# A change to a kernel

A Trainium2 kernel in raw Bass. Each change is traced through the code before it is run; then its result is given, and at the end why.

## The inputs

From the reference program:

~~~python
kernel_name = 'mk_macaron_d1_jaxref_r8_bceeae'
_drawn_inputs = setup_inputs
def setup_inputs(seed: int=0):
    np.random.seed(seed)
    _w = jnp.asarray
    def _L0_attn_setup():
        import jax, jax.numpy as jnp
        import numpy as np
        B, S, E, H = (2, 256, 128, 16)
        D = E // H
        key = jax.random.key(seed)
        ks = jax.random.split(key, 5)
        return {'hidden_states': jax.random.normal(ks[0], (B, S, E), dtype=jnp.float32), 'c_attn_w': jax.random.normal(ks[1], (E, 3 * E), dtype=jnp.float32) * 0.02, 'c_attn_b': jax.random.normal(ks[2], (3 * E,), dtype=jnp.float32) * 0.02, 'c_proj_w': jax.random.normal(ks[3], (E, E), dtype=jnp.float32) * 0.02, 'c_proj_b': jax.random.normal(ks[4], (E,), dtype=jnp.float32) * 0.02}
    _L0_attn_in = _L0_attn_setup()
    def _L0_ffn_setup():
        import jax, jax.numpy as jnp
        import numpy as np
        H, I, E_ROUTED, TOP_K = (128, 352, 7, 2)
        B, S = (4, 256)
        def _expert(h, g, u, d):
            return jnp.einsum('...i,hi->...h', jax.nn.silu(h @ g.T) * (h @ u.T), d)
        key = jax.random.key(seed)
        ks = jax.random.split(key, 10)
        sc = 0.02
        return {'x': jax.random.normal(ks[0], (B, S, H), dtype=jnp.float32), 'sg': jax.random.normal(ks[1], (I, H), dtype=jnp.float32) * sc, 'su': jax.random.normal(ks[2], (I, H), dtype=jnp.float32) * sc, 'sd': jax.random.normal(ks[3], (H, I), dtype=jnp.float32) * sc, 'rg': jax.random.normal(ks[4], (E_ROUTED, I, H), dtype=jnp.float32) * sc, 'ru': jax.random.normal(ks[5], (E_ROUTED, I, H), dtype=jnp.float32) * sc, 'rd': jax.random.normal(ks[6], (E_ROUTED, H, I), dtype=jnp.float32) * sc, 'wr': jax.random.normal(ks[7], (E_ROUTED, H), dtype=jnp.float32) * sc, 'rb': jnp.zeros((E_ROUTED,), dtype=jnp.float32)}
    _L0_ffn_in = _L0_ffn_setup()
    _d = {'L0_attn_hidden_states': _L0_attn_in['hidden_states'], 'L0_attn_c_attn_w': _L0_attn_in['c_attn_w'], 'L0_attn_c_attn_b': _L0_attn_in['c_attn_b'], 'L0_attn_c_proj_w': _L0_attn_in['c_proj_w'], 'L0_attn_c_proj_b': _L0_attn_in['c_proj_b'], 'L0_ffn_sg': _L0_ffn_in['sg'], 'L0_ffn_su': _L0_ffn_in['su'], 'L0_ffn_sd': _L0_ffn_in['sd'], 'L0_ffn_rg': _L0_ffn_in['rg'], 'L0_ffn_ru': _L0_ffn_in['ru'], 'L0_ffn_rd': _L0_ffn_in['rd'], 'L0_ffn_wr': _L0_ffn_in['wr'], 'L0_ffn_rb': _L0_ffn_in['rb']}
    _x0 = _d['L0_attn_hidden_states']
    _d['L0_attn_hidden_states'] = jax.random.normal(jax.random.fold_in(jax.random.key(seed), 1), (2, 1024, 128), dtype=_x0.dtype)
    del _x0
    return _d
def setup_inputs(seed=0):
    import zlib
    import numpy as np
    out = dict(_drawn_inputs(seed))
    spreads = {'L0_ffn_rb': (0.0, 0.8)}
    factors = {'L0_attn_c_attn_w': 8.0,
     'L0_attn_c_attn_b': 8.0,
     'L0_attn_c_proj_w': 8.0,
     'L0_attn_c_proj_b': 2.77,
     'L0_ffn_sg': 5.527,
     'L0_ffn_su': 5.253,
     'L0_ffn_sd': 5.278,
     'L0_ffn_rg': 8.0,
     'L0_ffn_ru': 8.0,
     'L0_ffn_rd': 8.0,
     'L0_ffn_wr': 8.0}
    for name, (base, spread) in spreads.items():
        noise = np.random.default_rng([zlib.crc32(name.encode()), seed]).standard_normal(out[name].shape)
        drawn = base * np.exp(spread * noise) if base else spread * noise
        out[name] = jnp.asarray(drawn.astype(out[name].dtype))
    for name, factor in factors.items():
        out[name] = (out[name] * factor).astype(out[name].dtype)
    return out
~~~

## The kernel

This version passes the check below. Parts that the changes do not touch are left out, as marked.

~~~python
from contextlib import ExitStack
import numpy as np
import concourse.bass as bass
from concourse import mybir
F32 = mybir.dt.float32
F32R = mybir.dt.float32r
BF16 = mybir.dt.bfloat16
ALU = mybir.AluOpType
ACT = mybir.ActivationFunctionType
AX = mybir.AxisListType
P = 128
BATCH, SEQ, EMB = 2, 1024, 128
# ... lines 13 to 38 left out
WHOLE = -(-(SEQ * 2 - ROUTED * (P - 1)) // P)
LISTS = [(0, WHOLE), (WHOLE, NJ - WHOLE)]
FIRST = (2 * SEQ + ROUTED * (P - 1)) // P
SEGS = 2 * ROUTED
REGION = TOKENS + P
EXTRA = NJ - 2 * TOKENS // P
SORTED = ROUTED * REGION + (EXTRA + 1) * P
FILLS = 2
BATCHES = [(0, 2), (2, 4), (6, 4), (10, 2), (12, 2)] + [(j, 4) for j in range(14, NJ, 4)]
assert sum(n for _, n in BATCHES) == NJ and {WHOLE, FIRST} <= {j for j, _ in BATCHES}
BATCH_OF = [b for b, (_, n) in enumerate(BATCHES) for _ in range(n)]
BEFORE = (TT, 11)
JOBS = [[("s", t) for t in range(b)] + [("r", j) for j in range(NJ)] + [("s", t) for t in range(b, TT)]
        for b in BEFORE]
NQ = NJ + TT
def shared_done(f, c):
    return max(q + 1 for q, (kind, t) in enumerate(JOBS[f]) if kind == "s" and t // TPC == c)
def n_bank(k, c):
    return (N_BANKS, MID_N_BANK, LATE_N_BANK)[k][c]
ONE_AT = (13, 9)
ONE_AT_AGAIN = (46, NQ)
ONE_UP = (NQ, NQ)
def at_bank(f, q):
    return AT_BANKS[q % 2 if ONE_AT[f] <= q < ONE_AT_AGAIN[f] else 0]
def up_bank(f, q):
    return q % 2 if q < ONE_UP[f] else 0
def batch_at(f, step):
    for b, (j, _) in enumerate(BATCHES):
        if step == BEFORE[f] + j - min(2 if f else max(b, 1), 1 if j == WHOLE else 2):
            return b
    return None
# ... lines 70 to 77 stand in the diff
ID, CODE = EMB, EMB + 1
def ring_count(f, ring, j):
    return 16 * (f * len(range(j % ring, NJ, ring)) + j // ring + 1)
HEAD_ROWS = P // 4
def maxima():
    whole = [[(i, 0, TPC)] for i in range(TPC, KT)]
    diagonal = [[(3, 0, 4)], [(7, 4, 4)], [(2, 0, 3)], [(6, 4, 3)], [(1, 0, 2), (5, 4, 2)], [(0, 0, 1), (4, 4, 1)]]
    kinds = whole + diagonal
    return [(kinds[k], j) for k in MAX_ORDER for j in range(4)]
MAX_ORDER = (1, 2, 0, 3, 6, 7, 8, 4, 5, 9)
MAXES = maxima()
NMAX = len(MAXES)
PER_HEAD = 2
def masked(n):
    i, k0, nb = MAXES[n][0][0]
    return k0 + nb == i + 1
PRODUCTS = [(0, 0), (1, 0), (3, 0), (2, 0)] + [(0, 1), (1, 1), (2, 1), (3, 1), (4, 1), (5, 1), (7, 1), (6, 1)]
NPV = len(PRODUCTS)
HALF_DONE = [TPC, NPV]
def query_range(kt, half):
    return max(kt * P, half * CHUNK), (half + 1) * CHUNK
def width(kt, half):
    q0, q1 = query_range(kt, half)
    return q1 - q0
STRIPS = [[0], [1, 2], [3], [4], [5], [6], [7], [8], [9, 10], [11]]
STRIP_OF = [w for w, products in enumerate(STRIPS) for _ in products]
UNITS = [(w, j) for w in range(len(STRIPS)) for j in range(4)]
NU = len(UNITS)
DIAGONAL = [PRODUCTS.index((kt, kt // TPC)) for kt in range(KT)]
MASK_ORDER = sorted(range(KT), key=lambda kt: DIAGONAL[kt])
def strip_width(w):
    return sum(width(*PRODUCTS[n]) for n in STRIPS[w])
def units_for(n):
    return 4 * (STRIP_OF[n] + 1)
PROBS = 4 * CHUNK
WIDE = [w for w in range(len(STRIPS)) if strip_width(w) == CHUNK]
NARROW = [w for w in range(len(STRIPS)) if strip_width(w) < CHUNK]
def freed_by(w):
    at, among, ring = (WIDE.index(w), WIDE, PROBS // CHUNK) if w in WIDE else (NARROW.index(w), NARROW, len(NARROW))
    before = among[(at - ring) % len(among)]
    return STRIPS[before][-1] + 1 - (NPV if at < ring else 0)
NARROW_WIDTH = CHUNK // 2
FREED_BY = [freed_by(w) for w in range(len(STRIPS))]
AHEAD = 12
LEAD = 22
MT_LATER = 3
OUT_AT = (10, 24)
def ring_of_body(nxt, nxt2):
    a = [("max", 1, n) for n in range(LEAD, NMAX)] if nxt else []
    b = [("max", 2, n) for n in range(LEAD)] if nxt2 else []
    ring = a[:OUT_AT[0]] + [("out", -1, 1)] + a[OUT_AT[0]:] + b[:MT_LATER]
    if nxt:
        ring += [("mrow", 1, 0), ("mrow", 1, 1)]
    ring += b[MT_LATER:]
    ring.insert(min(len(ring), OUT_AT[1]), ("out", 0, 0))
    return ring
RING_PROLOGUE = [("max", 0, n) for n in range(NMAX)] + [("max", 1, 0), ("mrow", 0, 0), ("mrow", 0, 1)] + \
                [("max", 1, n) for n in range(1, LEAD)]
LOOPED = GROUPS - 2
# ... lines 137 to 143 stand in the diff
def count(p, u, each, more):
    return p * (3 * each) + (u * each + more)
def loads(p, u, d):
    return p + ((u + d) // 3 + 1)
G_BANK, U_BANK, Y_BANK, Z_BANK, R_BANK = (0, 2), (1, 3), 4, 6, 7
AT_BANKS = (5, 7)
N_BANKS = (5, 4, 6, 6)
RING, SLOTS, O_BANK, END_BANK = (2, 5, 7, 3), (0, 1, 4), 6, 5
MID_N_BANK, Q_BANK, V_BANK = (7, 6, 0, 1), (7, 6, 6, 4), (6, 4, 0, 1)
WEIGHTS = [(w, slice(0, 1)) for w in ("g", "u")] + \
          [(w, slice(x0, x1)) for w in ("g", "u") for x0, x1 in ((1, 4), (4, EXPERTS))]
SHARED_WEIGHTS = 2
ROUTED_WEIGHTS = list(range(SHARED_WEIGHTS, len(WEIGHTS)))
RING_LAST = RING0[LAST] + RINGN * (GROUPS - 1)
EARLY_BANKS = [RING[(RING_LAST + k) % len(RING)] for k in range(3)]
PT_BANK = [EARLY_BANKS[0], EARLY_BANKS[1], 6, 7]
PM_BANK = [EARLY_BANKS[0], EARLY_BANKS[1], 6, 7]
LATE_N_BANK = [EARLY_BANKS[2], EARLY_BANKS[1], 7, 6]
R_BANKS = [[R_BANK, R_BANK], [EARLY_BANKS[0], R_BANK]]
N_CONST = 6
N_CONST2 = 6
N_SPARES = 4
N_GIVEN = 6
N_NAT = 13
N_SMALL, N_BIAS = 3, 5
N_CONST_DMA = 3
class Chip:
    pass
def place_memory(K, ctx):
    def sem(name):
        return ctx.enter_context(K.nc.semaphore(name))
    def sb(name, shape, dt=F32, scope=ctx):
        return scope.enter_context(K.nc.sbuf_tensor(name, shape, dt))
    K.z_dram = [K.nc.dram_tensor(f"z_rows{f}", (SORTED, ROW), F32, kind="Internal").ap() for f in range(2)]
    K.y_dram = [K.nc.dram_tensor(f"y_rows{f}", (SPARES + 2 * TOKENS, EMB), F32, kind="Internal").ap() for f in range(2)]
    K.q_dram = K.nc.dram_tensor("q_stack", (GROUPS * 4, 32, SEQ), F32, kind="Internal").ap()
    K.k_dram = K.nc.dram_tensor("k_stack", (GROUPS * 4, 32, SEQ), F32, kind="Internal").ap()
    K.out_tiles = K.result.rearrange("b (t p) e -> p (b t) e", p=P)
    K.x = sb("x", [P, TT, EMB])
    with ExitStack() as s:
        K.wall = sb("wall", [P, EXPERTS * WCOLS], F32R, scope=s)
    K.wall_f = sb("wall_f", [P, EXPERTS * WCOLS])
    K.small = {}
    for w in ("q", "v", "p"):
        for part in ("h", "l"):
            K.small[w + part] = sb(f"w{w}_{part}", [P, EMB], F32R)
    K.rw = sb("rw", [P, 2 * NGATE], F32R)
    K.ident = sb("ident", [P, P])
    K.ident_b = sb("ident_b", [P, P], BF16)
    K.mask_b = sb("mask_b", [P, P], BF16)
    K.b_q = sb("b_q", [P, 1])
    K.b_k = sb("b_k", [P, 1])
    K.b_qk = sb("b_qk", [P, 1])
    K.b_v = sb("b_v", [P, EMB])
    K.b_p = sb("b_p", [P, EMB])
    K.rb_row = sb("rb_row", [P, NGATE])
    K.rank = sb("rank", [P, NGATE])
    K.rank_i = sb("rank_i", [P, NGATE], mybir.dt.int32)
    K.lane_i = sb("lane_i", [P, 1], mybir.dt.int32)
    K.lane = sb("lane", [P, 1])
    K.stats = sb("stats", [P, NCH, TPC, 6])
    K.mv = sb("mv", [P, NCH, TPC, 2])
    K.var_e = sb("var_e", [P, NCH, TPC])
    K.half_neg = sb("half_neg", [P, TPC])
    K.rstd = sb("rstd", [P, NCH, TPC])
    K.mr_neg = sb("mr_neg", [P, NCH, TPC])
    K.z0 = sb("z0", [P, TPC, EMB])
    K.before_b = sb("before_b", [P, P], BF16)
    K.ones_b = sb("ones_b", [P, P], BF16)
    K.tile0 = sb("tile0", [P, NJ])
    K.ids = sb("ids", [P, TT])
    K.again = sb("again", [P, NGATE, TT])
    K.zero = sb("zero", [P, ROW])
    K.w = sb("w", [P, 2, TT])
    K.region = sb("region", [P, NGATE])
    K.spare = sb("spare", [P, NJ])
    K.rows_at = sb("rows_at", [P, NJ], mybir.dt.int32)
    K.d_run = sb("d_run", [P, NGATE * TT])
    K.d_cnt = sb("d_cnt", [P, N_CNT, NGATE])
    K.d_used = sb("d_used", [P, 1 + NGATE])
    K.pad_at = sb("pad_at", [P, ROUTED], mybir.dt.int32)
    K.to_row = sb("to_row", [P, NJ], mybir.dt.int32)
    K.slots = sb("slots", [P, SPAN], mybir.dt.int32)
    K.e_row = sb("e_row", [P, NJ])
    K.id_row = sb("id_row", [P, NJ])
    K.w_at = sb("w_at", [P, NJ], mybir.dt.int32)
# ... lines 230 to 291 left out
        K.zrow[1] = sb("zrow_late", [P, TT, ROW], scope=s)
    zrows = [[rows[:, c * TPC:(c + 1) * TPC, 0:EMB] for c in range(NCH)] for rows in K.zrow]
    K.z = [zrows[0], [K.z0[:, :, :], z1[:, :, :]] * 2, zrows[1]]
# ... lines 295 to 297 left out
    K.yc = [(yc0, yc1)[c // 2][:, c % 2] for c in range(NCH)]
# ... lines 299 to 305 left out
    K.q_f, K.q_h, K.q_l = ([early_q[:, c % 2, :] if c < 2 else late_q[:, c % 2, :] for c in range(NCH)]
                           for early_q, late_q in ((q_f0, q_f1), (q_h0, q_h1), (q_l0, q_l1)))
    with ExitStack() as s:
        K.o_all = sb("o_all", [P, GROUPS + 1, KT, 32], scope=s)
        K.probs = sb("probs", [P, 4 * PROBS], scope=s)
        K.vg = sb("vg", [P, KT, 4, 32], scope=s)
        K.queries = [None, None, sb("queries2", [P, SEQ], F32R, scope=s)]
        K.ot = sb("ot", [P, 2, CHUNK], scope=s)
        K.queries[0] = sb("queries0", [P, SEQ], F32R, scope=s)
        K.v_all = sb("v_all", [P, GROUPS, KT, 32], scope=s)
        K.queries[1] = sb("queries1", [P, SEQ], F32R, scope=s)
        K.rsum = sb("rsum", [P, 16, 1], scope=s)
        K.mxp = sb("mxp", [P, 4, KT, PER_HEAD], scope=s)
        K.nmax = sb("nmax", [P, 4, KT], scope=s)
        K.mm_hl = sb("mm_hl", [P, 2, 4, KT], F32R, scope=s)
        K.m_rows = sb("m_rows", [64, P], F32R, scope=s)
    K.psum = ctx.enter_context(K.nc.psum_tensor("psum", [P, 8, CHUNK], F32))
    K.ld = {n: sem(f"ld_{n}") for n in ("shared", "g", "u", "d", "small", "bias", "const", "out")}
    K.ld_x = [sem(f"ld_x{c}") for c in range(3)]
    K.passed = sem("passed")
    K.consts = sem("consts")
    K.w_hi, K.w_lo, K.w_lo_shared = sem("w_hi"), sem("w_lo"), sem("w_lo_shared")
    K.sw_hi, K.sw_lo = sem("sw_hi"), sem("sw_lo")
    K.padded, K.blank, K.padded0 = sem("padded"), sem("blank"), sem("act_padded")
    K.wiped, K.ranked = sem("wiped"), sem("ranked")
    K.NS = [{n: sem(f"n{k}_{n}") for n in
                  ("mv", "rstd", "mr", "z", "tr", "hi", "lo")} for k in range(3)]
    K.RS = {n: sem(f"r_{n}") for n in ROUTE_STEPS}
    K.FF = [{n: sem(f"f{k}_{n}") for n in
                 ("up", "silu", "act", "tr", "at", "down", "yev", "ids", "zt", "zhi", "zlo", "mix", "weighted")} for k in range(2)]
    K.z_sc = [sem(f"z_sc{h}") for h in range(2)]
    K.spares, K.given = sem("spares"), sem("given")
    K.numbered, K.rows_known = sem("numbered"), sem("rows_known")
    K.blank_rows = [sem(f"blank_rows{f}") for f in range(2)]
    K.z_ld = [sem(f"z_ld{b}") for b in range(len(BATCHES))]
    K.y_st = [sem(f"y_st{v}") for v in range(RING_Y)]
    K.y_ld = [sem(f"y_ld{c}") for c in range(NCH)]
    K.consts2 = sem("consts2")
    K.rested, K.rests = sem("rested"), 0
    K.A = {n: sem(f"a_{n}") for n in
            ("qk", "q", "qf", "qh", "ql", "v", "vev", "vb",
             "ring", "taken", "mm", "sp", "ex", "mk", "pv", "oev", "vg", "ready", "nm", "rs", "og", "otr", "oh", "ol", "op", "bp", "xup")}
    K.q_st = [sem(f"q_st{c}") for c in range(NCH)]
    K.q_first = sem("q_first")
    K.k_st = [sem(f"k_st{c}") for c in range(NCH)]
    K.ld_k = [sem(f"ld_k{u}") for u in range(3)]
    K.ld_r = [sem(f"ld_r{u}") for u in range(3)]
# ... lines 353 to 356 left out
def bank(K, n):
    return K.psum[:, n, :]
# ... lines 359 to 366 left out
def norm_sums_dve(K, k, c):
    e, v = K.nc.vector, norm_place(k, c)
    if k == 1:
        e.wait_ge(K.FF[0]["mix"], 2 * (c + 1))
# ... lines 371 to 443 left out
def logits_pe(K, f, k, c):
# ... lines 445 to 450 left out
    if f == 0 and c == 2:
        e.wait_ge(K.RS["slot"], routed(0, 0, "slot", 1))
# ... lines 453 to 458 left out
ROUTE_STEPS = {"log": NCH, "biased": 1, "step": 12, "apart": 1, "tanh": 1, "w": 2, "pos": 1, "cnt": 13, "slot": 5, "at": 8}
# ... lines 460 to 477 left out
    e.tensor_tensor(r_log, r_log, logits[:, :, NGATE:], ALU.add).then_inc(s["step"], 1)
# ... lines 479 to 490 left out
        e.tensor_reduce(r_m, r_log, AX.X, ALU.max).then_inc(s["step"], 1)
        return
    e.wait_ge(s["step"], routed(f, h, "step", 2))
    e.tensor_tensor(r_c, r_log, wide_of(r_m), ALU.is_equal).then_inc(s["step"], 1)
    e.wait_ge(s["step"], routed(f, h, "step", 3))
    e.tensor_tensor(r_c, r_c, rank, ALU.mult).then_inc(s["step"], 1)
    e.wait_ge(s["step"], routed(f, h, "step", 4))
    e.tensor_reduce(code, r_c, AX.X, ALU.max).then_inc(s["step"], 1)
    e.wait_ge(s["step"], routed(f, h, "step", 5))
    e.tensor_tensor(sel[:, 0], r_c, wide_of(code), ALU.is_equal).then_inc(s["step"], 1)
# ... lines 501 to 546 left out
def slots_dve(K, f, h, run, first):
# ... lines 548 to 550 left out
    e.tensor_tensor(pos, run, before, ALU.add).then_inc(s["slot"], 1)
    e.wait_ge(s["slot"], routed(f, h, "slot", 1))
    e.tensor_tensor(pos, pos, first.unsqueeze(2).to_broadcast([P, NGATE, TT]), ALU.add).then_inc(s["slot"], 1)
    e.wait_ge(s["slot"], routed(f, h, "slot", 2))
    e.tensor_tensor(pos, pos, chosen(K, f, h).rearrange("p r t e -> p e (r t)"), ALU.mult).then_inc(s["slot"], 1)
    e.wait_ge(s["slot"], routed(f, h, "slot", 3))
    e.tensor_reduce(K.d_slot[:, :], pos.rearrange("p e g -> p g e"), AX.X, ALU.add).then_inc(s["slot"], 1)
    e.wait_ge(s["slot"], routed(f, h, "slot", 4))
    e.tensor_copy(K.slots[:, :].rearrange("p (r t) -> p r t", t=TT)[:, :, t0:t1],
                  K.d_slot[:, :].rearrange("p (r t) -> p r t", t=HALF)).then_inc(s["slot"], 1)
# ... lines 561 to 664 left out
def up_pe(K, f, q, base):
# ... lines 666 to 679 left out
    if f == 1 and q == 0:
        e.wait_ge(K.RS["slot"], routed(f, 0, "slot", 1))
# ... lines 682 to 689 left out
def act_tr_pe(K, f, q):
# ... lines 691 to 699 left out
    if q == ONE_AT[f]:
        e.wait_ge(K.RS["slot"], routed(f, 1, "slot", 1))
    for _ in range(TR_AWAKE.get((f, q), 0)):
        busy_pe(K, bank(K, at_bank(f, q)))
# ... lines 704 to 708 left out
def down_pe(K, f, q, base):
# ... lines 710 to 716 left out
    for k in range(3):
        ins = e.matmul(bank(K, Y_BANK)[:, 0:EMB], K.at[:, q % 2, k * P:(k + 1) * P], weight(K.wall_f, base, DN + k * EMB, EMB),
# ... lines 719 to 722 left out
def rows_tr_pe(K, f, b):
    e, s = K.nc.tensor, K.FF[f]
    if f == 0 and b == 0:
        e.wait_ge(K.w_lo, len(ROUTED_WEIGHTS))
    if b:
        e.wait_ge(s["zlo"], b)
    j0, n = BATCHES[b]
    if batch_late(f, b):
        for _ in range(ROWS_AWAKE[f]):
            busy_pe(K, bank(K, Z_BANK))
    e.wait_ge(K.z_ld[b], rows_loaded(f, b))
    for j in range(j0, j0 + n):
        ins = e.transpose(bank(K, Z_BANK)[:, (j - j0) * P:(j - j0 + 1) * P], rows_of(K, slice(j, j + 1))[:, 0, 0:EMB], K.ident[:, :])
    ins.then_inc(s["zt"], 1)
def load_place(K, f, j):
    if j in (0, WHOLE):
        K.nc.tensor.wait_ge(K.RS["at"], routed(f, 0 if j == 0 else 1, "at", 8))
    _, got = K.nc.values_load_multi_w_load_instructions(
        K.w_at[0:1, j:j + 1], engines=(mybir.EngineType.PE,), min_val=0, max_val=(ROUTED - 1) * WCOLS,
        skip_runtime_bounds_check_because="the number of a routed expert times a constant")
    return got[0]
def ffn_pe(K, f):
    e, bases = K.nc.tensor, {}
    for step in range(NQ + 2):
        if f == 0 and step == 0:
            e.wait_ge(K.w_lo_shared, SHARED_WEIGHTS)
        for what, c in (FRONT_PE if f == 0 else TAIL_PE).get(step, ()):
            late_pe(K, f, what, c)
        b = batch_at(f, step)
        if b is not None and not batch_late(f, b):
            rows_tr_pe(K, f, b)
        if step < NQ:
# ... lines 755 to 761 stand in the diff
            late_pe(K, f, what, c)
        if 0 <= step - 1 < NQ:
            act_tr_pe(K, f, step - 1)
        if step >= 2 and (f, step - 2) != (1, LAST_ROUTED):
            down_pe(K, f, step - 2, bases.get(step - 2, 0))
        if (f, step - 1) == (1, LAST_ROUTED):
            down_pe(K, f, step - 1, bases[step - 1])
        if batch_late(f, b):
            rows_tr_pe(K, f, b)
def silu_of(K, f, q):
    return K.v_all[:, 0:2, :, :].rearrange("p g t m -> p (g t m)")[:, 0:HID] if (f, q) == (1, 0) else K.silu[:, q % 2, :]
def silu_act(K, f, q):
    e, s = K.nc.scalar, K.FF[f]
    e.wait_ge(s["up"], q + 1)
    e.activation(silu_of(K, f, q), bank(K, G_BANK[up_bank(f, q)])[:, 0:HID], ACT.Silu).then_inc(s["silu"], 1)
def at_act(K, f, q):
    e, s = K.nc.scalar, K.FF[f]
    e.wait_ge(s["tr"], q + 1)
    if q >= 2:
        e.wait_ge(s["down"], q - 1)
    e.copy(K.at[:, q % 2, :], bank(K, at_bank(f, q))[:, 0:ACOLS]).then_inc(s["at"], 1)
def rows_hi_act(K, f, b):
    e, s = K.nc.scalar, K.FF[f]
    j0, n = BATCHES[b]
    e.wait_ge(s["zt"], b + 1)
    if b >= 2:
        e.wait_ge(s["up"], BEFORE[f] + BATCHES[b - 1][0])
    e.copy(K.zs_h[:, b % 2, 0:n * P], bank(K, Z_BANK)[:, 0:n * P]).then_inc(s["zhi"], 1)
def ffn_act(K, f):
    for step in range(NQ + 1):
        for what, c in TAIL_ACT.get(step, ()) if f == 1 else ():
# ... lines 793 to 826 left out
def rows_lo_dve(K, f, b):
# ... lines 828 to 830 left out
    e.tensor_tensor(K.zs_l[:, b % 2, 0:n], bank(K, Z_BANK)[:, 0:n], K.zs_h[:, b % 2, 0:n].bitcast(F32), ALU.subtract)\
     .then_inc(s["zlo"], 1)
def yev_dve(K, f, q):
# ... lines 834 to 836 left out
    if kind == "r":
        if n >= RING_Y:
            e.wait_ge(K.y_st[n % RING_Y], ring_count(f, RING_Y, n - RING_Y))
        e.tensor_copy(K.ys[:, n % RING_Y, :], bank(K, Y_BANK)[:, 0:EMB]).then_inc(s["yev"], 1)
    else:
        e.scalar_tensor_tensor(K.x[:, n, :], bank(K, Y_BANK)[:, 0:EMB], 0.5, K.x[:, n, :], ALU.mult, ALU.add).then_inc(s["yev"], 1)
def mix_dve(K, f, c):
# ... lines 844 to 852 left out
    ins.then_inc(s["mix"], 1)
def mix_rest_dve(K, f, c):
    e, s = K.nc.vector, K.FF[f]
    x = K.x[:, c * TPC:(c + 1) * TPC, :]
    e.wait_ge(s["mix"], 2 * c + 1)
    e.wait_ge(s["weighted"], c + 1)
    e.tensor_tensor(x, x, K.yc[c][:, 1, :, :], ALU.add).then_inc(s["mix"], 1)
# ... lines 860 to 867 left out
def last_mix_dve(K, c, r):
# ... lines 869 to 872 left out
    if c == 2 and r == 1:
        e.wait_ge(s["mix"], 2 * c + 1)
# ... lines 875 to 877 left out
    ins.then_inc(s["mix"], 1)
# ... lines 879 to 886 left out
def last_sum_dve(K, c, r):
    e, x = K.nc.vector, K.x[:, c * TPC:(c + 1) * TPC, :]
    e.wait_ge(K.FF[1]["mix"], 2 * c + 1)
    e.wait_ge(K.FF[1]["weighted"], c)
    e.tensor_tensor(x, x, K.yc[c][:, r, :, :], ALU.add).then_inc(K.FF[1]["mix"], 1)
# ... lines 892 to 900 left out
def add_both_pool(K, c):
    e, x = K.nc.gpsimd, K.x[:, c * TPC:(c + 1) * TPC, :]
    e.wait_ge(K.FF[0]["yev"], shared_done(0, c))
    for r in range(2):
        e.wait_ge(K.ranked, 2 * (c - 2) + r + 1)
        if r == 1:
            e.wait_ge(K.FF[0]["mix"], 2 * c + 1)
        e.tensor_tensor(x, x, K.yc[c][:, r, :, :], ALU.add).then_inc(K.FF[0]["mix"], 1)
# ... lines 909 to 913 left out
def ffn_dve(K, f):
    for step in range(NQ + 2):
# ... lines 916 to 932 left out
        for what, c in BEHIND_DVE[f].get(step, ()):
# ... lines 934 to 957 left out
def sort_part_pool(K, f, h, first=0, last=SPAN):
    e, (t0, t1) = K.nc.gpsimd, PARTS[h]
    if first == 0:
# ... lines 961 to 964 left out
        e.wait_ge(K.RS["slot"], routed(f, h, "slot", 5))
# ... lines 966 to 988 left out
def rows_load_sp(K, f):
    e, known = K.nc.sync, []
    for b, (j0, n) in enumerate(BATCHES):
# ... lines 992 to 1011 left out
        for j, row in zip(range(j0, j0 + n), rows):
# ... lines 1013 to 1031 left out
def store_out(K, c):
    K.nc.sync.wait_ge(K.FF[1]["mix"], 2 * (c + 1))
# ... lines 1034 to 1061 left out
def blank_part_sp(K, p, u):
    flat = K.z_dram[1].rearrange("r c -> (r c)").rearrange("(a g n) -> a g n", a=FILLS * LOOPED, g=GROUPS * 4)
    zeros = K.q_dram[:, 0:8, :].rearrange("g r t -> g (r t)")[:, 0:flat.shape[2]]
    for k in range(FILLS):
        K.nc.sync.dma_start(flat[at(count(p, u, FILLS, k), 1)].rearrange("a g n -> (a g) n"), zeros)\
         .then_inc(K.blank_rows[1], 16)
def start_act(K):
    e = K.nc.scalar
    e.dma_start(K.nat_attn[:, :], K.attn_w).then_inc(K.ld["small"], 16)
    e.dma_start(K.nat_proj[:, :], K.proj_w).then_inc(K.ld["small"], 16)
    e.wait_ge(K.padded, 2)
    e.dma_start(K.nat_route[:, 0:ROUTED], K.route_w).then_inc(K.ld["small"], 16)
# ... lines 1074 to 1133 left out
def wipe_pool(K, u, part):
    e, n = K.nc.gpsimd, SEQ // 2
    if (u, part) == (0, 0):
        e.wait_ge(K.w_lo, len(ROUTED_WEIGHTS))
# ... lines 1138 to 1141 left out
def query_weights_pe(K):
    e = K.nc.tensor
    e.wait_ge(K.ld["small"], 16 * N_SMALL)
# ... lines 1145 to 1150 left out
def router_weights_act(K):
    e = K.nc.scalar
    e.wait_ge(K.ld["small"], 16 * N_SMALL)
    e.wait_ge(K.padded, 1)
    e.copy(K.rw[:, 0:NGATE], K.nat_route[:, :]).then_inc(K.sw_hi, 1)
def small_weights_act(K):
    e = K.nc.scalar
    for w, src in small_sources(K):
        e.copy(K.small[w + "h"][:, :], src).then_inc(K.sw_hi, 1)
def query_weights_act(K):
    e = K.nc.scalar
    e.wait_ge(K.A["qk"], 1)
    e.copy(K.small["qh"][:, :], bank(K, AT_BANKS[0])[:, 0:EMB]).then_inc(K.sw_hi, 1)
# ... lines 1164 to 1170 left out
def weights_hi_act(K, m):
    e, w = K.nc.scalar, WEIGHTS[m][0]
    src, hi, _ = weights_of(K, m)
    if m < SHARED_WEIGHTS:
        e.wait_ge(K.ld["shared"], 16 * 3)
    else:
        e.wait_ge(K.ld[w], 16)
    e.copy(hi, src).then_inc(K.w_hi, 1)
# ... lines 1179 to 1182 left out
def weights_lo_pool(K, m):
    e, (src, hi, lo) = K.nc.gpsimd, weights_of(K, m)
    e.wait_ge(K.w_hi, m + 1)
    e.tensor_tensor(lo, src, hi.bitcast(F32), ALU.subtract).then_inc(K.w_lo_shared, 1)
# ... lines 1187 to 1191 left out
def query_weights_dve(K):
    e = K.nc.vector
    e.wait_ge(K.sw_hi, 4)
    e.tensor_tensor(K.small["ql"][:, :], bank(K, AT_BANKS[0])[:, 0:EMB], K.small["qh"][:, :].bitcast(F32), ALU.subtract)\
     .then_inc(K.sw_lo, 1)
    e.tensor_tensor(K.b_qk[:, :], bank(K, AT_BANKS[0])[:, EMB:EMB + 1], K.b_k[:, :], ALU.add).then_inc(K.sw_lo, 1)
def weights_small_dve(K):
    for w, src in small_sources(K):
        K.nc.vector.tensor_tensor(K.small[w + "l"][:, :], src, K.small[w + "h"][:, :].bitcast(F32), ALU.subtract)\
# ... lines 1201 to 1205 left out
def v_pe(K, c):
# ... lines 1207 to 1213 left out
    for t in range(TPC):
        tc = slice(c * CHUNK + t * P, c * CHUNK + (t + 1) * P)
        ins = three(K, e, bank(K, V_BANK[c])[:, t * P:(t + 1) * P], (K.zt_h[1][:, tc], K.zt_l[1][:, tc]),
                    (K.small["vh"][:, :], K.small["vl"][:, :]))
    ins.then_inc(K.A["v"], 1)
def q_pe(K, c):
# ... lines 1220 to 1223 left out
    three(K, e, bank(K, Q_BANK[c]), (K.small["qh"][:, :], K.small["ql"][:, :]), (K.zt_h[1][:, cols], K.zt_l[1][:, cols]))\
# ... lines 1225 to 1299 left out
def ring_pe(K, what, d, n, p, u, r, r_bank, whole=False):
# ... lines 1301 to 1311 left out
    elif what == "mrow":
        e.wait_ge(K.A["mm"], count(p, u, 1, d + 2))
        ins = e.transpose(bank(K, r_bank)[0:32, 0:P],
                          K.mm_hl[:, n, :, :].bitcast(F32).rearrange("p j i -> p (j i)"), K.ident[:, :])
    else:
        e.wait_ge(K.A["oev"], count(p, u, 2, 2 * d + n + 2))
# ... lines 1318 to 1320 left out
def unit_pe(K, p, u, d, n, start=False, whole=False):
# ... lines 1322 to 1324 left out
    if not start:
        e.wait_ge(K.A["ex"], count(p, u, NU, d * NU + n - 2))
    if n == 0:
        e.wait_ge(K.ld_r[v], 32 * loads(p, u, d))
    for product in STRIPS[w]:
        kt, half = PRODUCTS[product]
        q0, q1 = query_range(kt, half)
        ins = e.matmul(slot(K, u, d, n)[:, at0:at0 + q1 - q0], K.keys[v][rows, j, kt * P:(kt + 1) * P],
# ... lines 1333 to 1335 left out
def slot(K, u, d, n):
    return bank(K, SLOTS[((u + d) * NU + n) % 3])
# ... lines 1338 to 1348 left out
def pv_pe(K, p, u, n):
    e, (kt, half) = K.nc.tensor, PRODUCTS[n]
    if n == DIAGONAL[kt]:
        e.wait_ge(K.A["mk"], count(p, u, KT, MASK_ORDER.index(kt) + 1))
    else:
        e.wait_ge(K.A["ex"], count(p, u, NU, units_for(n)))
    if n == 0:
        e.wait_ge(K.A["vg"], count(p, u, 1, 1))
    if kt == 0:
        e.wait_ge(K.A["oev"], count(p, u, 2, half + 1))
    q0, q1 = query_range(kt, half)
    for j in range(4):
        ins = e.matmul(bank(K, O_BANK)[32 * j:32 * j + 32, q0 - half * CHUNK:q1 - half * CHUNK],
                       K.vg[:, kt, j, :], probs_of(K, n)[:, j, :],
                       start=(kt == 0), stop=(n + 1 in HALF_DONE), skip_group_check=True)
    ins.then_inc(K.A["pv"], 1)
def pe_body(K, p, u, kind):
    ring, took, early, products = RINGS[kind], 0, list(EARLY_PE[kind]), list(range(NPV))
    units = [(0, n) for n in range(AHEAD, NU)] + ([(1, n) for n in range(AHEAD)] if kind != LAST else [])
    masks = [k for k, (kind_of, _, n) in enumerate(ring) if kind_of == "max" and masked(n)]
    for what in ORDERS[kind]:
        if what in "Uu":
            unit_pe(K, p, u, *units.pop(0), whole=what == "u")
        elif what == "R":
            kind_of, dd, n = ring[took]
            assert took not in masks
            number = count(p, u, RINGN, RING0[kind] + took)
            ring_pe(K, kind_of, dd, n, p, u, number, RING[number % len(RING)])
            took += 1
        elif what == "K":
            k = masks.pop(0)
            number = count(p, u, RINGN, RING0[kind] + k)
            mask_pe(K, ring[k][2], number, RING[number % len(RING)])
        elif what == "E":
# ... lines 1383 to 1394 stand in the diff
def busy_pe(K, dst):
    for _ in range(2):
        full_pe(K, dst)
SECOND_PE = {0: (("v", 0), ("v", 1)), 26: (("n_tr", 2),), 30: (("n_tr", 3),), 31: (("q", 2),), 32: (("v", 2),),
             34: (("q", 3),), 36: (("v", 3),)}
SECOND_DVE = {18: (("n_stats", 2),), 21: (("n_mr", 2), ("n_stats", 3)), 23: (("n_mr", 3),), 28: (("n_lo", 2),), 32: (("n_lo", 3),)}
FILLED = range(2, 30)
UNITS_FROM = max(RING_PROLOGUE.index(("mrow", 0, 1)) + 5, len(RING_PROLOGUE) - AHEAD)
def attn_pe(K):
    e = K.nc.tensor
    for r, (what, d, n) in enumerate(RING_PROLOGUE):
        if r == 0:
            e.wait_ge(K.FF[0]["act"], NQ)
        elif r == 1:
            e.wait_ge(K.FF[0]["at"], NQ)
        elif r == 2:
            e.wait_ge(K.A["qf"], 1)
        for step, c in SECOND_PE.get(r, ()):
            late_pe(K, 0, step, c)
        if r == UNITS_FROM:
            e.wait_ge(K.A["vev"], NCH)
            e.wait_ge(K.A["qf"], NCH)
        if r >= UNITS_FROM:
            unit_pe(K, 0, 0, 0, r - UNITS_FROM, start=r - UNITS_FROM < 3, whole=True)
        if r in FILLED:
            if r >= len(RING):
                e.wait_ge(K.A["taken"], r + 1 - len(RING))
            full_pe(K, bank(K, RING[r % len(RING)]))
        ring_pe(K, what, d, n, 0, 0, r, RING[r % len(RING)], whole=True)
    for n in range(len(RING_PROLOGUE) - UNITS_FROM, AHEAD):
        unit_pe(K, 0, 0, 0, n, start=n < 3, whole=True)
# ... lines 1426 to 1431 left out
def ring_dve(K, what, d, n, p, u, r, r_bank, start=False):
    e = K.nc.vector
    e.wait_ge(K.A["ring"], r + 1)
    if what == "max":
        if n == 0:
            e.wait_ge(K.A["nm"], count(p, u, 2, 2 * d + 1))
# ... lines 1438 to 1443 left out
        if n == NMAX - 1:
            e.wait_ge(K.A["taken"], r + 1)
            e.wait_ge(K.A["mm"], count(p, u, 1, d + 1))
            e.tensor_reduce(K.nmax[:, :, :], K.mxp[:, :, :, :], AX.X, ALU.max, negate=True).then_inc(K.A["nm"], 1)
            e.wait_ge(K.A["nm"], count(p, u, 2, 2 * d + 2))
            e.tensor_copy(K.mm_hl[:, 0, :, :], K.nmax[:, :, :]).then_inc(K.A["nm"], 1)
            e.wait_ge(K.A["nm"], count(p, u, 2, 2 * d + 3))
# ... lines 1451 to 1456 left out
    else:
# ... lines 1458 to 1460 left out
        e.wait_ge(K.A["rs"], count(p, u, 2, 2 * d + n + 2))
        dst = K.o_all[:, at(count(p, u, 1, d + 1), 1), 4 * n:4 * n + 4, :].rearrange("p g t (j c) -> p (g t j) c", c=HDIM)
        e.tensor_tensor(dst, b[:, :, 0:HDIM], K.rsum[:, :, :].to_broadcast([P, 16, HDIM]), ALU.mult)\
         .then_inc(K.A["taken"], 1)
def dve_body(K, p, u, kind):
    for k, (what, d, n) in enumerate(RINGS[kind]):
        for step, c in EARLY_DVE.get((kind, k), ()):
            late_dve(K, 1, step, c)
        number = count(p, u, RINGN, RING0[kind] + k)
# ... lines 1470 to 1484 left out
def unit_act(K, p, u, d, n):
    e = K.nc.scalar
    w, j = UNITS[n]
    freed = count(p, u, NPV, d * NPV + FREED_BY[w])
    e.wait_ge(K.A["sp"], count(p, u, NU, d * NU + n + 1))
    if j == 0 and freed > 0:
        e.wait_ge(K.A["pv"], freed)
    e.activation(strip_of(K, w)[:, j, :], slot(K, u, d, n)[:, 0:strip_width(w)], ACT.Exp, scale=SCALE).then_inc(K.A["ex"], 1)
def oev_act(K, p, u, kind, half):
    e = K.nc.scalar
    e.wait_ge(K.A["pv"], count(p, u, NPV, HALF_DONE[half]))
# ... lines 1496 to 1499 left out
    e.wait_ge(K.A["ring"], count(p, u, RINGN, at0 + 1))
    e.copy(K.ot[:, half, :], bank(K, O_BANK)).then_inc(K.A["oev"], 1)
def act_body(K, p, u, kind):
    for d, n in [(0, n) for n in range(AHEAD, NU)] + ([(1, n) for n in range(AHEAD)] if kind != LAST else []):
# ... lines 1504 to 1523 left out
def mask_pool(K, p, u, kt):
    e = K.nc.gpsimd
    e.wait_ge(K.A["ex"], count(p, u, NU, units_for(DIAGONAL[kt])))
# ... lines 1527 to 1530 left out
def vg_pool(K, p, u):
    e = K.nc.gpsimd
    if p or u:
        e.wait_ge(K.A["pv"], count(p, u, NPV, 0))
    src = K.v_all[:, at(count(p, u, 1, 0), 1), :, :].rearrange("p g t (j c) -> p (g t j) c", c=HDIM)
# ... lines 1536 to 1577 left out
def queries_load(K, p, u, d):
    v, row = (u + d) % 3, count(p, u, 4, 4 * d)
    K.nc.sync.dma_start(K.queries[v][:, :].bitcast(F32), K.q_dram[at(row, 4)].rearrange("g r t -> (g r) t"))\
     .then_inc(K.ld_k[v], 16)
def keys_load(K, p, u, d):
    v, row = (u + d) % 3, count(p, u, 4, 4 * d)
# ... lines 1584 to 1595 left out
def sp_body(K, p, u, kind):
    if kind == LOOP:
        K.nc.sync.wait_ge(K.A["sp"], count(p, u, NU, 1))
        stack_load(K, p, u, 2)
    rows_load(K, p, u, 1, [count(p, u, RINGN, RING0[kind] + RINGS[kind].index(("mrow", 1, n))) for n in range(2)])
    if kind == LOOP:
        blank_part_sp(K, p, u)
def attn_sp(K):
# ... lines 1604 to 1619 left out
    e.wait_ge(K.FF[0]["mix"], 4)
# ... lines 1621 to 1643 left out
def proj_mm(K, c):
    e, u = K.nc.tensor, c % 2
    e.wait_ge(K.A["ol"], c + 1)
    for t in range(TPC):
        tc = slice(t * P, (t + 1) * P)
        ins = three(K, e, bank(K, PM_BANK[c])[:, tc], (K.ao_h[:, u, tc], K.ao_l[:, u, tc]), (K.small["ph"][:, :], K.small["pl"][:, :]))
# ... lines 1650 to 1667 left out
    e.copy(K.ao_h[:, u, :], bank(K, PT_BANK[c])).then_inc(K.A["oh"], 1)
def proj_lo_dve(K, c):
    e, u = K.nc.vector, c % 2
    e.wait_ge(K.A["oh"], c + 1)
    e.tensor_tensor(K.ao_l[:, u, :], bank(K, PT_BANK[c]), K.ao_h[:, u, :].bitcast(F32), ALU.subtract).then_inc(K.A["ol"], 1)
def proj_x_dve(K, c):
    e = K.nc.vector
    e.wait_ge(K.A["op"], c + 1)
    xc = K.x[:, c * TPC:(c + 1) * TPC, :]
    e.tensor_tensor(xc, xc, bank(K, PM_BANK[c]).rearrange("p (t e) -> p t e", e=EMB), ALU.add).then_inc(K.A["xup"], 1)
def proj_bias_pool(K, c):
    xc = K.x[:, c * TPC:(c + 1) * TPC, :]
    K.nc.gpsimd.tensor_tensor(xc, xc, K.b_p[:, :].unsqueeze(1).to_broadcast([P, TPC, EMB]), ALU.add)\
     .then_inc(K.A["bp"], 1)
EARLY_PE = [(), (("proj_tr", 0), ("proj_tr", 1), ("proj", 0), ("proj", 1)),
            (("norm_tr", 0), ("norm_tr", 1), ("logits", 0), ("logits", 1), ("places", 0), ("up", 0))]
OEV_BEHIND = [((0, 18), (1, 10)), ((0, 18), (1, 10)), ((0, 18), (0, 39))]
EARLY_ACT = {(LAST_BUT_ONE, 0, 15): (("gather", 0),), (LAST_BUT_ONE, 0, 20): (("gather", 1),),
             (LAST_BUT_ONE, 0, 36): (("proj", 0),), (LAST_BUT_ONE, 0, 39): (("proj", 1),),
             (LAST, 0, 15): (("norm_hi", 0),), (LAST, 0, 19): (("norm_hi", 1),), (LAST, 0, 39): (("table", 0),)}
EARLY_DVE = {(LAST_BUT_ONE, len(RINGS[LAST_BUT_ONE]) - 1): (("proj_lo", 0), ("proj_lo", 1)),
             (LAST, 0): (("x", 0), ("stats", 0), ("x", 1), ("stats", 1), ("mr", 0), ("mr", 1), ("z", 0), ("z", 1)),
             (LAST, 1): (("norm_lo", 0), ("norm_lo", 1), ("router", (0, 0)), ("router", (0, 1)), ("places", 0),
                         ("segments", 0), ("lists", (0, 0)), ("lists", (0, 1)), ("lists", (0, 2)), ("lists", (0, 3)))}
FRONT_PE = {10: (("places", 1),), 47: (("n_tr", 0),), 48: (("q", 0),), 49: (("n_tr", 1),), 50: (("q", 1),)}
BETWEEN_ACT = [{0: (("query", 0),), 1: (("hi0", 2),), 4: (("hi0", 3),), 48: (("q", 0),), 50: (("q", 1),)}, {}]
BEHIND_ACT = [{3: (("z0", 3),), **{step: (("weights", m),) for step, m in zip((1, 5, 7, 9), ROUTED_WEIGHTS)},
               20: (("tanh", 0),), 42: (("weigh", 0),), 44: (("weigh", 1),), 45: (("n_z", 0),), 46: (("n_hi", 0),),
               47: (("n_z", 1),), 48: (("n_hi", 1),)},
              {2: (("z", 2),), 3: (("norm_hi", 2), ("norm_hi", 3)), 20: (("tanh", 0),), 39: (("weigh", 0),), 41: (("weigh", 1),), 52: (("results", 1),)}]
FRONT_DVE = {0: (("router", (0, 0)), ("router", (0, 1))), 1: (("places", 0), ("var0", 3)), 3: (("mr0", 3),), 4: (("segments", 0),),
# ... lines 1699 to 1705 stand in the diff
               10: (("lists", (1, 1)),), 11: (("lists", (1, 2)),), 12: (("lists", (1, 3)),), 22: (("weights", 0),),
               39: (("mix_first", 0),), 40: (("mix_rest", 0),), 41: (("mix_first", 1),), 42: (("mix_rest", 1),), 54: (("last_mix", (2, 0)), ("last_mix", (2, 1)))}]
FRONT_POOL = {25: 0, 27: 1}
TAIL_PE = {2: (("proj", 2), ("proj", 3)), 4: (("norm_tr", 2), ("norm_tr", 3))}
BETWEEN_PE = [{0: (("query", 0), ("places", 0)), 1: (("tr0", 2),), 3: (("logits0", 2),), 4: (("tr0", 3),), 5: (("logits0", 3),)}, {1: (("proj_tr", 2), ("proj_tr", 3)), 4: (("logits", 2), ("logits", 3)), 6: (("places", 1),)}]
BETWEEN_DVE = [{1: (("lo0", 2),), 4: (("lo0", 3),)}, {4: (("router", (1, 0)), ("router", (1, 1))), 6: (("places", 1),)}]
TAIL_ACT = {0: (("gather", 2), ("silu", 0), ("gather", 3), ("proj", 2), ("proj", 3))}
def late_pe(K, f, step, c):
    if step == "proj_tr":
        proj_tr_pe(K, c)
    elif step == "proj":
        proj_mm(K, c)
    elif step == "norm_tr":
        norm_tr_pe(K, 2, c)
    elif step == "logits":
        logits_pe(K, 1, 2, c)
    elif step == "places":
        places_pe(K, f, c)
    elif step == "up":
        K.nc.tensor.wait_ge(K.A["ex"], count(LOOP3, 1, NU, NU))
        up_pe(K, f, c, 0)
    elif step == "query":
        query_weights_pe(K)
    elif step == "tr0":
        norm_tr_pe(K, 0, c)
    elif step == "logits0":
        logits_pe(K, 0, 0, c)
    elif step == "n_tr":
        norm_tr_pe(K, 1, c)
    elif step == "q":
        q_pe(K, c)
    else:
        v_pe(K, c)
def late_act(K, f, step, c):
# ... lines 1740 to 1747 left out
    elif step == "query":
# ... lines 1749 to 1753 left out
    elif step == "weights":
        weights_hi_act(K, c)
# ... lines 1756 to 1773 left out
def late_dve(K, f, step, c):
# ... lines 1775 to 1795 left out
    elif step == "query":
        query_weights_dve(K)
    elif step == "small":
        weights_small_dve(K)
    elif step == "weights_lo":
# ... lines 1801 to 1811 left out
    elif step == "weights":
        weights_dve(K, f)
    elif step == "mix":
# ... lines 1815 to 1822 left out
    elif step == "n_stats":
        norm_stats_dve(K, 1, c)
    elif step == "n_mr":
# ... lines 1826 to 1832 left out
def build(nc, tokens, attn_w, attn_b, proj_w, proj_b, gate_s, up_s, down_s, gate_r, up_r, down_r,
# ... lines 1834 to 1838 left out
    K.gate_r, K.up_r, K.down_r = gate_r, up_r, down_r
    K.route_w, K.route_b = route_w, route_b
    with ExitStack() as ctx:
        place_memory(K, ctx)
        block = ctx.enter_context(K.nc.Block())
        @block.sync
        def _(e):
            start_sp(K)
            rows_load_sp(K, 0)
            results_load(K, e, 0, 0, (0, 1))
            attn_sp(K)
            rows_load_sp(K, 1)
            ffn_sp(K)
        @block.tensor
        def _(e):
            e.wait_ge(K.consts, 1)
            e.wait_ge(K.consts2, 1)
            for _ in range(WARM):
                busy_pe(K, bank(K, G_BANK[0]))
            e.wait_ge(K.consts, N_CONST)
            norm_tr_pe(K, 0, 0)
            norm_tr_pe(K, 0, 1)
            busy_pe(K, bank(K, G_BANK[0]))
            busy_pe(K, bank(K, G_BANK[0]))
            logits_pe(K, 0, 0, 0)
            logits_pe(K, 0, 0, 1)
            ffn_pe(K, 0)
            attn_pe(K)
            ffn_pe(K, 1)
        @block.scalar
        def _(e):
# ... lines 1870 to 1879 stand in the diff
            results_load(K, e, 0, 1, (0, 1))
            v_act(K, 0)
            v_act(K, 1)
            weigh_both_act(K, 2)
            weigh_both_act(K, 3)
            norm_z_act(K, 1, 2)
            norm_hi_act(K, 1, 2)
            norm_z_act(K, 1, 3)
            norm_hi_act(K, 1, 3)
            q_act(K, 2)
            keys_store(K, e, 2)
            q_act(K, 3)
            keys_store(K, e, 3)
            v_act(K, 2)
            v_act(K, 3)
            attn_act(K)
            ffn_act(K, 1)
            last_weigh_act(K, 3, 0)
        @block.gpsimd
        def _(e):
# ... lines 1900 to 1908 stand in the diff
            e.wait_ge(K.NS[1]["z"], 2)
            proj_bias_pool(K, 0)
            proj_bias_pool(K, 1)
            v_bias_pool(K, 0)
            v_bias_pool(K, 1)
            add_both_pool(K, 2)
            add_both_pool(K, 3)
            norm_rstd_pool(K, 1, 2)
            norm_rstd_pool(K, 1, 3)
            outputs_pool(K)
            q_rest_pool(K, 2)
            q_rest_pool(K, 3)
            v_bias_pool(K, 2)
            v_bias_pool(K, 3)
            attn_pool(K)
            sort_part_pool(K, 1, 0, LAST_POOL.count("s"), 4)
            pad_pool(K, 1)
            sort_part_pool(K, 1, 0, 4, 8)
            norm_rstd_pool(K, 2, 2)
            sort_part_pool(K, 1, 0, 8, 9)
            norm_rstd_pool(K, 2, 3)
            ids_pool(K, 1, 1)
            sort_part_pool(K, 1, 0, 9)
            sort_part_pool(K, 1, 1)
            scatters_pool(K, 1)
        @block.vector
        def _(e):
            for c in range(2):
                e.wait_ge(K.ld_x[c], 16)
                norm_stats_dve(K, 0, c)
# ... lines 1939 to 1981 left out
~~~

## The check

Each version is built for the chip and then run in the instruction-level simulator with its race detector on. The run must end, and the outputs must be finite and agree with the reference within bounds. A version can fail by a data race, a semaphore race, a deadlock, NaN or inf, wrong values, a read of memory that it has not written, or a refusal by the build. The simulator fills memory that was never written with NaN and refuses most reads of bytes that still belong to an earlier tile.

## Change 1, to the kernel above

~~~diff
--- before.py
+++ after.py
@@ -70,8 +70,8 @@
 def batch_late(f, b):
     return b is not None and BATCHES[b][0] == WHOLE
 WARM = 5
-AWAKE = [{0: 2, 1: 1}, {}]
-ROWS_AWAKE = (2, 0)
+AWAKE = [{0: 2, 1: 1, 9: 1, 11: 1}, {}]
+ROWS_AWAKE = (2, 3)
 TR_AWAKE = {(0, 43): 3}
 RING_Y = 8
 ROW = EMB + 2
@@ -137,7 +137,7 @@
 LOOP3 = LOOPED // 3
 LOOP, LAST_BUT_ONE, LAST = 0, 1, 2
 RINGS = [ring_of_body(True, True), ring_of_body(True, False), ring_of_body(False, False)]
-ORDERS = ['KKRUURKaKKURRUURaKKKURRURUaaKKRURURKKRURUaKKUURRKKURURKKUURRRURaRUUURRRRURRUaRURRUUaURRUaUURRaRURURUKaKURRUKKRRUUKKaURRU', 'KKRUURKaKKURRUURaKKKURRURUaaKKRURURKKRURUaKKUURRKKURURKKUURRuauuuRRRuuauEuuauEuauuauuEuauuuEuauu', 'RuuauuEuauuEuEaauuuuEauuuuuuuEauuuRuuauuuauaaaaEW']
+ORDERS = ['KKRUURKaKKURRUURaKKKURRURUaaKKRURURKKRURUaKKUURRKKURURKKUURRRURaRUUURRRRURRUaRURRUUaURRUaUURRaRURURUKaKwURRUKKRRwUUKKaURRU', 'KKRUURKaKKURRUURaKKKURRURUaaKKRURURKKRURUaKKUURRKKURURKKUURRuauuuRRRuuauEuuauEuauuauuEuauuuEuauu', 'RuuauuEuauuEuEaauuuuEauuuuuuuEauuuRuuauuuauaaaaEW']
 RINGN = len(RINGS[LOOP])
 RING0 = [len(RING_PROLOGUE), len(RING_PROLOGUE), len(RING_PROLOGUE) + len(RINGS[LAST_BUT_ONE]) - RINGN]
 RING_END = RING0[LAST] + RINGN * (GROUPS - 1) + len(RINGS[LAST])
@@ -755,7 +755,7 @@
             if f == 0 or step > 0:
                 up_pe(K, f, step, bases.get(step, 0))
             for _ in range(AWAKE[f].get(step, 0)):
-                busy_pe(K, bank(K, Y_BANK))
+                busy_pe(K, bank(K, Z_BANK if step > 1 else Y_BANK))
             if JOBS[f][step + 1:step + 2] and JOBS[f][step + 1][0] == "r":
                 bases[step + 1] = load_place(K, f, JOBS[f][step + 1][1])
         for what, c in BETWEEN_PE[f].get(step, ()):
@@ -1383,12 +1383,17 @@
             late_pe(K, 1, *early.pop(0))
         elif what == "W":
             awake_pe(K, p, u, units[0][1] if units else NU + 3)
+        elif what == "w":
+            loop_awake_pe(K, p, u, *units[0])
         else:
             pv_pe(K, p, u, products.pop(0))
     assert took == len(ring) and not early and not units and not products and not masks
 def awake_pe(K, p, u, n):
     K.nc.tensor.wait_ge(K.A["ex"], count(p, u, NU, min(n - 2, NU)))
     busy_pe(K, slot(K, u, 0, n))
+def loop_awake_pe(K, p, u, d, n):
+    K.nc.tensor.wait_ge(K.A["ex"], count(p, u, NU, d * NU + n - 2))
+    full_pe(K, slot(K, u, d, n))
 def full_pe(K, dst):
     K.nc.tensor.matmul(dst, K.ones_b[:, :], K.ident_b[:, :].unsqueeze(1).to_broadcast([P, CHUNK // P, P]), start=True,
                        stop=True, skip_group_check=True)
@@ -1699,7 +1704,7 @@
              5: (("lists", (0, 0)), ("lists", (0, 1))), 6: (("lists", (0, 2)), ("lists", (0, 3))),
              7: (("router", (1, 0)),), 8: (("router", (1, 1)),), 10: (("places", 1),), 14: (("segments", 1),),
              15: (("lists", (1, 0)),), 16: (("lists", (1, 1)),), 17: (("lists", (1, 2)),), 18: (("lists", (1, 3)),)}
-BEHIND_DVE = [{0: (("query", 0),), **{step: (("weights_lo", m),) for step, m in zip((3, 6, 12, 13), ROUTED_WEIGHTS)}, 19: (("small", 0),), 22: (("weights", 0),), 42: (("mix", 0),), 43: (("n_stats", 0),), 44: (("mix", 1),), 45: (("n_mr", 0), ("n_stats", 1)),
+BEHIND_DVE = [{0: (("query", 0),), **{step: (("weights_lo", m),) for step, m in zip((3, 6, 12, 13), ROUTED_WEIGHTS)}, 19: (("small", 0),), 22: (("weights", 0),), 42: (("mix", 0),), 43: (("n_stats", 0),), 44: (("n_mr", 0), ("mix", 1)), 45: (("n_stats", 1),),
                46: (("n_mr", 1), ("n_lo", 0)), 48: (("q_lo", 0), ("n_lo", 1)), 50: (("q_lo", 1),)},
               {0: (("proj_lo", 2), ("proj_lo", 3)), 1: (("x", 2), ("stats", 2), ("x", 3), ("sums", 3), ("mr", 2), ("var", 3)), 2: (("z", 3),),
                3: (("norm_lo", 2), ("norm_lo", 3)), 8: (("segments", 1),), 9: (("lists", (1, 0)),),
@@ -1870,10 +1875,10 @@
             start_act(K)
             norm_z_act(K, 0, 0)
             router_weights_act(K)
-            weights_hi_act(K, 0)
             norm_hi_act(K, 0, 0)
             norm_hi_act(K, 0, 1)
-            weights_hi_act(K, 1)
+            for m in range(SHARED_WEIGHTS):
+                weights_hi_act(K, m)
             small_weights_act(K)
             norm_z_act(K, 0, 2)
             ffn_act(K, 0)
@@ -1900,9 +1905,9 @@
             start_pool(K)
             norm_rstd_pool(K, 0, 0)
             norm_rstd_pool(K, 0, 1)
-            weights_lo_pool(K, 0)
             norm_rstd_pool(K, 0, 2)
-            weights_lo_pool(K, 1)
+            for m in range(SHARED_WEIGHTS):
+                weights_lo_pool(K, m)
             sort_part_pool(K, 0, 0)
             sort_part_pool(K, 0, 1)
             scatters_pool(K, 0)
~~~

### Trace

1. The diff, hunk by hunk.
   - `AWAKE[0]` gains steps 9 and 11, one `busy_pe` each. `ROWS_AWAKE[1]` goes from 0 to 3, so there are fills on `Z_BANK` (6) in the second feed-forward.
   - `ORDERS[LOOP]` gains two `w`.
   - The `AWAKE` fill goes to bank 6 when `step > 1`, otherwise to bank 4.
   - `loop_awake_pe` waits on `A["ex"]` and writes one score slot (banks 0, 1, 4).
   - `BEHIND_DVE[0]`: `n_mr` 0 moves from step 45 to step 44, ahead of `mix` 1.
   - ACT: `weights_hi_act(0)` moves behind `norm_hi_act` 0 and 1 (`w_hi`).
   - Pool: `weights_lo_pool(0)` moves behind `norm_rstd_pool(K, 0, 2)` (`w_lo_shared`).

2. Constants. There are 2048 tokens, so TT = 16. WHOLE = ceil((2048 - 889)/128) = 10, and FIRST = 2937 // 128 = 22. NJ = 38 fits both `BATCHES` (14 + 6·4) and the routed row bound, so NQ = 54. `BEFORE = (16, 11)`.

3. Fills at steps 9 and 11 of the first feed-forward, on bank 6. Does a reader of bank 6 still run?
   - Batch 0 comes at step 16 + 0 - 1 = 15, and batch 1 at 16 + 2 - 1 = 17. No row transposes sit in bank 6 at steps 9 or 11.
   - The other user is `N_BANKS = (5, 4, 6, 6)`: `tr0` 2 at step 1 and `tr0` 3 at step 4, read by ACT (`hi0`) and DVE (`lo0`).
   - PE runs `("logits0", 3)` at step 5. Its product takes the high and low parts of chunk 3, both evacuated from bank 6. The wait itself is in left-out lines 445 to 450. A three-term product without the low part would already race in the passing version, since those parts are its operands, so PE has seen both reads finished before step 9.
   - `up_pe` uses banks 0 to 3, `down_pe` bank 4, `at_bank(0, q)` bank 5 below q = 13, and logits and places bank 7. Nothing else printed touches bank 6 here.
   - The later transposes at step 15 come from the same engine, whose matmuls complete in program order. A transpose overwrites, so the fill leaves no sum behind.

4. Fills at steps 0 and 1 keep `Y_BANK`, since `step > 1` is false. `down_pe` starts at step 2. Unchanged.

5. Operands of `busy_pe`: `ones_b` and `ident_b` in bf16, output [P, 512] fp32, exactly one bank. The tensor block already waited for `K.consts` and `K.consts2` and used them in its warm-up. Written and legal.

6. `ROWS_AWAKE[1] = 3`. The late batch is the one with j0 = 10, so b = 3, at step 11 + 10 - 1 = 20.
   - `rows_tr_pe` first runs `e.wait_ge(s["zlo"], b)`, that is zlo >= 3. That means the DVE reads of batches 0 to 2 are over. The DVE subtraction reads `zs_h` of the same batch, which ACT produced from bank 6, so the ACT read is over too.
   - The fills come after this wait and before `z_ld`. No reader can be active in bank 6.
   - `LATE_N_BANK[3]`, `PT_BANK[3]` and `PM_BANK[2..3]` name banks 7 or 6, but at steps up to 4, long before step 20. Batches 0 to 2 of this phase (steps 9, 11, 15) already overwrite bank 6 after them.
   - The added fills signal nothing, so no count moves.

7. The `w` entries. The old tail is `...UKaKURRUKKRRUUKKaURRU`, the new one `...UKaKwURRUKKRRwUUKKaURRU`. Only two letters are added; the numbers of U, R, K and a are the same, so the closing assertion holds.
   - U's after the first `w`: U, U, U, U, U, U = 6. With `units` ending at (1, 11), `units[0]` is (1, 6). After the second `w` four remain, giving (1, 8). The list is not empty at either.

8. Is the slot free? NU = 10·4 = 40. For (1, 6) with p, u: the wait is `ex >= 120p + 40u + 40 + 4`. The slot index is ((u + 1)·40 + 6) % 3, last used by unit (1, 3).
   - Unit (1, 3) raises `ex` to base + 40 + 4 when its Exp completes. The wait matches exactly, so the only reader of that bank is done.
   - For (1, 8) the wait is base + 46, and unit (1, 5) raises `ex` to base + 46. Exact again.
   - `unit_pe` then waits for the same value before its own matmuls, so the `w` adds no dependency and no new cycle. Each `w` is directly followed by U.
   - Ring banks (2, 5, 7, 3) and `O_BANK` 6 are disjoint from slots 0, 1, 4.

9. Could the fill corrupt the scores through the has_written bits? The bits in a slot are already set by earlier units, so the unit's matmuls must begin with `start` in the passing code. Lines 1333 to 1335 are left out. The Trainium skill's page on PSUM says that a `first_mm` matmul overwrites what it addresses, and that any matmul write sets bits. A narrow strip followed by a wide one in the same slot could differ only if `start` were absent. The existing `awake_pe` in LAST fills slots the same way.

10. A full-height fill followed by row-sliced keys in the same bank: could these collide as different row tiles? The fill spans all 128 rows, so a 32-row tile overlaps its row groups and cannot run beside it as an independent tile. `ring_pe(..., whole=True)` and FILLED also pair a full fill with a following write to the same bank.

11. `n_mr` 0 at step 44. Its stats, `n_stats` 0, run at step 43, still before. The rstd of chunk 0 must come from another engine or from DVE; the producer for k = 1 lies in left-out lines. Could it wait on `mix` 1? Chunk 0's rstd depends on chunk 0's variance, with `mv` signalled at step 43. A dependency on chunk 1's mix has no data reason, though the Pool order inside `scatters_pool` is not printed. `n_stats` 1 stays after `n_mr` 0. `mix` 0 before `mix` 1 also holds, as do the mr counts for 0 and 1.

12. ACT reorder. `w_hi` increments stay in order 0, 1. `weights_lo_pool(m)` waits for m + 1. Can `norm_hi_act` need w_hi? It needs PE's `norm_tr` 0 and 1, which precede every weight wait; the one on `w_lo_shared >= 2` is in `ffn_pe` step 0, after the logits. No cycle.

13. Pool reorder. `norm_rstd_pool(K, 0, 2)` waits on DVE statistics of chunk 2. The old order already had it before `weights_lo_pool(1)`, so it cannot need `w_lo_shared` 2, and the only printed wait on that semaphore is for 2. Increments still total 2, both from Pool. The moved subtraction reads `src` and `hi`, guarded by `w_hi`.

14. Weighing. No printed line breaks. The riskiest new access is the fill of a score slot inside the loop, closed by `K.nc.tensor.wait_ge(K.A["ex"], count(p, u, NU, d * NU + n - 2))`. The next is bank 6 at step 9, resting on the logits of chunk 3. The residual doubt is the unseen producer of `n_mr` 0's rstd, where a deadlock would appear. The expectation is that the version passes.

Verdict before the run: it passes the check (chance of passing: 88 in 100).

### Result

The version passed the check. It also gave the right result on a Trainium2 chip.

## Why change 1 passed

A near version failed with a data race:

~~~text
PsumBankConflict: PSUM bank conflict (core 0): DVE READ(psum) and the earlier PE WRITE(psum) both use PSUM bank 4, partitions 0-31, and nothing orders them: the earlier instruction is PE instruction #179 and engine DVE is only synchronized with PE instructions through #171.
Prior Instruction I-1121 :  PE Matmult out=[dt.float32@psum_set+2048:[[4096, 128], [1, 512]]] in=[dt.bfloat16@ident_b_set:[[128, 128], [0, 4], [1, 128]], dt.bfloat16@ones_b_set:[[128, 128], [1, 128]]] start_tensor_calc=True stop_tensor_calc=True tile_size=(128, 128) tile_position=(0, 0) 
[cut]
~~~

From that version to this one:

~~~diff
--- before.py
+++ after.py
@@ -756,5 +756,5 @@
                 up_pe(K, f, step, bases.get(step, 0))
             for _ in range(AWAKE[f].get(step, 0)):
-                busy_pe(K, bank(K, Y_BANK))
+                busy_pe(K, bank(K, Z_BANK if step > 1 else Y_BANK))
             if JOBS[f][step + 1:step + 2] and JOBS[f][step + 1][0] == "r":
                 bases[step + 1] = load_place(K, f, JOBS[f][step + 1][1])
~~~

The place most easily broken is the new `busy_pe` at steps 9 and 11 of the first feed-forward. It runs after `up_pe` and before that step's `down_pe`, so at step 9 the last result in `Y_BANK` (4) is q = 6, written at step 8. The DVE reads it in `yev_dve` with `scalar_tensor_tensor(..., bank(K, Y_BANK)[:, 0:EMB], ...)`, and no printed wait puts the fill after that read.

The near version filled bank 4 there. Its message names a PE matmul of `ones_b` and `ident_b`, 512 columns at `psum_set+2048` (bank 4), against a DVE read synchronized only through #171, while the fill is #179. The DVE read is likely `yev_dve` near step 9 or 11; the message is cut.

`Z_BANK if step > 1 else Y_BANK` moves those fills to bank 6. Its chunk 3 use ends before `logits0` 3 at step 5, whose waits are left out, and the first row transposes come at step 15. The fills at steps 0 and 1 keep bank 4, as in the old kernel, which passed: `down_pe` begins only at step 2, and the bank's earlier use, the norm transposes of chunk 1 (`N_BANKS[1]` is 4), comes before `logits_pe(K, 0, 0, 1)`, whose waits are left out.

The deciding rule comes from the message and the Trainium skill's PSUM page: two engines on one bank and quadrant must be ordered.

The trace in hindsight. The forecast was right. Step 3 decided it: bank 6 is idle at steps 9 and 11, between the norm transposes of chunk 3 and batch 0 at step 15. Step 4 noted that `down_pe` starts at step 2, but never asked what bank 4 would have met at step 9, which is the near version's fault.

Step 6 omits `PT_BANK[2]`, also bank 6, but its use at step 1 is covered by "steps up to 4". Steps 3, 9 and 11 rested on left-out lines: the logits wait, the `start` flag, and the rstd producer. The pass settles the doubt about a deadlock at `n_mr` 0 and shows no conflict in the simulator; the chip's result was also right.

To carry over. When a dummy matmul is added to keep the PE busy, find the last result written to its target bank before that point, and check that the PE has already waited for that result's reader; a bank that is free in the first steps may be in use later in the same loop.
